# Causal attention with layer normalisation and a top-two routed MLP

A Trainium2 kernel in raw Bass, and a series of changes to it. Each change is traced through the code, then its result is given.

Stage 1 walks four batches of 128-row tiles: PE forms scores, turned probabilities and products in PSUM banks, ACT takes exponentials and rounded high parts, DVE takes low parts, row statistics and residuals, Pool doubles the residual, and SP moves rows between HBM and the four-slot `tok` ring. Most matrix operands are kept as a high and a low float32r part, and `split_product` adds three of the four partial products. Stage 2 takes the normalised rows back from `x1_scratch` in groups of 512 through the two slots of `x1_in`; DVE transposes them into `x1t_f`, ACT rounds them into `x1t_hi`, and PE, ACT, DVE and Pool run the router and the MLP. Stage-2 buffers reuse the SBUF of stage 1, with `not_yet_free` as a spacer in front of `h1_hi`. Only counted semaphores order the engines and the DMA queues.

## The inputs

The reference program's inputs, by name, type and shape:

~~~text
L0_attn_x: float32 [4, 2048, 512]
L0_attn_qkv: float32 [512, 1536]
L0_attn_o_proj: float32 [512, 512]
L0_attn_gamma: float32 [512]
L0_attn_beta: float32 [512]
L0_ffn_w1: float32 [512, 512]
L0_ffn_w3: float32 [512, 512]
L0_ffn_w2: float32 [512, 512]
L0_ffn_wr: float32 [8, 512]
~~~

## The kernel

This version passes the check below. Parts that the changes do not touch are left out, as marked.

~~~python
from contextlib import ExitStack
import concourse.bass as bass
from concourse import mybir
from concourse.alu_op_type import AluOpType as ALU
F32 = mybir.dt.float32
F32R = mybir.dt.float32r
BF16 = mybir.dt.bfloat16
U32 = mybir.dt.uint32
ACT = mybir.ActivationFunctionType
AX = mybir.AxisListType
P = 128
D = 512
DC = D // P
EPS = 1e-5
MASKED = -3.0e38
E = 8
TOP_K = 2
DMA = 16
def attention_mlp(nc, x, wq_t, wk_t, wv_t, wo, gamma, beta, w1_t, w3_t, w2_t, wr_t, out):
    B, S = 4, x.shape[0] // 4
    TILES = S // P
    GROUP = 4
    GROUPS = TILES // GROUP
    SCALE = float(D) ** -0.5
    def chunks(t):
        return t // GROUP + 1
    def key_start(t, c):
        return GROUP * P * c - (P if c == chunks(t) - 1 and t % GROUP == 0 and t else 0)
    def width(t, c):
        return (key_start(t, c + 1) if c + 1 < chunks(t) else (t + 1) * P) - key_start(t, c)
    SLOTS = 4
    USES = TILES // SLOTS
    BEFORE = [sum(chunks(u) for u in range(t)) for t in range(TILES + 1)]
    CHUNKS = BEFORE[TILES]
    x1_scratch = nc.dram_tensor("x1_scratch", [B * S, D], F32, kind="Internal").ap()
    with ExitStack() as whole:
        def sb(name, shape, dt=F32, ctx=whole):
            return ctx.enter_context(nc.sbuf_tensor(name, shape, dt))
        def sem(name):
            return whole.enter_context(nc.semaphore(name))
        psum = whole.enter_context(nc.psum_tensor("psum", [P, 8, 512], F32))
        ident = sb("ident", [P, P])
        ident_bf = sb("ident_bf", [P, P], BF16)
        mask_bf = sb("mask_bf", [P, P], BF16)
        unused = sb("unused", [P, 1])
        minus_half = sb("minus_half", [P, 2])
        gamma_sb = sb("gamma_sb", [P, DC])
        beta_sb = sb("beta_sb", [P, DC])
        stage01 = ExitStack()
        whole.enter_context(stage01)
        m_hi = sb("m_hi", [P, DC, D], F32R)
        m_lo = sb("m_lo", [P, DC, D], F32R)
        wvo_hi = sb("wvo_hi", [P, DC, D], F32R)
        wvo_lo = sb("wvo_lo", [P, DC, D], F32R)
        w1_hi, w1_lo, w3_hi, w3_lo = m_hi, m_lo, wvo_hi, wvo_lo
        xin = sb("xin", [P, 2, D])
        stats = sb("stats", [P, 4, 6])
        meanvar = sb("meanvar", [P, 4, 2])
        eps = sb("eps", [P, 2])
        minus_one = sb("minus_one", [P, 2])
        var_eps = sb("var_eps", [P, 4])
        minus_mean = sb("minus_mean", [P, 4])
        rstd = sb("rstd", [P, 4])
        shift = sb("shift", [P, 4])
        xt_hi = sb("xt_hi", [P, DC, S], F32R, stage01)
        xt_lo = sb("xt_lo", [P, DC, S], F32R, stage01)
        affine = sb("affine", [P, 512], F32, stage01)
        tok = sb("tok", [P, SLOTS, D], F32, stage01)
        rowmax4 = sb("rowmax4", [P, 4], F32, stage01)
        rowmax = sb("rowmax", [P, 1], F32, stage01)
        bias = sb("bias", [P, 2], F32, stage01)
        sums4 = sb("sums4", [P, 2, 4], F32, stage01)
        rowsum = sb("rowsum", [P, 1], F32, stage01)
        rinv = sb("rinv", [P, 2], F32, stage01)
        setup = ExitStack()
        raw = [sb(f"raw{i}", [P, DC, D], F32, setup) for i in range(4)]
        raw_hi = [sb(f"raw_hi{i}", [P, DC, D], F32R, setup) for i in range(4)]
        raw_lo = [sb(f"raw_lo{i}", [P, DC, D], F32R, setup) for i in range(4)]
        setup.close()
        v_hi = sb("v_hi", [P, TILES, D], F32R, stage01)
        v_lo = sb("v_lo", [P, TILES, D], F32R, stage01)
        g_hi = sb("g_hi", [P, DC, GROUP * P], F32R, stage01)
        g_lo = sb("g_lo", [P, DC, GROUP * P], F32R, stage01)
        probs = sb("probs", [P, S], F32, stage01)
        pt_hi = sb("pt_hi", [P, 2, GROUP * P], F32R, stage01)
        pt_lo = sb("pt_lo", [P, 2, GROUP * P], F32R, stage01)
        stage01.close()
        TURN0 = 4
        ATTN = 6
        XBANK = 7
        consts_memset = sem("consts_memset")
        consts_ready = sem("consts_ready")
        small_consts_ready = sem("small_consts_ready")
        affine_loaded = sem("affine_loaded")
        PARTS = (slice(0, 1), slice(1, DC))
        weights_loaded = [[sem(f"weights_loaded{i}_{part}") for part in range(2)] for i in range(4)]
        weights_hi = sem("weights_hi")
        weights_split = sem("weights_split")
# ... lines 99 to 105 left out
        xt_hi_ready = sem("xt_hi_ready")
        xt_ready = sem("xt_ready")
        g_projected = sem("g_projected")
        g_hi_ready = sem("g_hi_ready")
        g_ready = sem("g_ready")
        v_projected = sem("v_projected")
        v_hi_ready = sem("v_hi_ready")
        v_ready = sem("v_ready")
        scores_ready = sem("scores_ready")
        bias_ready = sem("bias_ready")
        probs_ready = sem("probs_ready")
        probs_turned = sem("probs_turned")
        pt_hi_ready = sem("pt_hi_ready")
        pt_ready = sem("pt_ready")
        pv_done = sem("pv_done")
        res_loaded = [sem(f"res_loaded{i}") for i in range(SLOTS)]
        res_doubled = sem("res_doubled")
        attn_read = sem("attn_read")
        x1_ready = sem("x1_ready")
        x1_stored = [sem(f"x1_stored{i}") for i in range(SLOTS)]
        out_ready = sem("out_ready")
        out_stored = [sem(f"out_stored{i}") for i in range(SLOTS)]
        x_variance = sem("x_variance")
        x_rstd = sem("x_rstd")
        x_shift = sem("x_shift")
        variance_ready = sem("variance_ready")
        rstd_ready = sem("rstd_ready")
        shift_ready = sem("shift_ready")
        own = sem("own")
        PAIRS = TILES // 2
        FIRST_PAIRS = 3
        PEELED = 2
        XUNITS = 4
        def turn_bank(n):
            return TURN0 + n % 2
        TURNS = []
        for t in range(TILES):
            if t < GROUP:
                TURNS.append(("v", t))
            if t % GROUP == GROUP - 1 and t + 1 < TILES:
                TURNS += [("v", t + 1 + j) for j in range(GROUP)]
            TURNS += [("p", t, c) for c in range(chunks(t))]
        def turn_use(t, c):
            return TURNS.index(("p", t, c))
        def v_use(tile):
            return TURNS.index(("v", tile))
        NG = B * S // (GROUP * P)
        stage2 = ExitStack()
        whole.enter_context(stage2)
        x1_in = sb("x1_in", [P, 2, DC, GROUP * P], F32, stage2)
        x1t_hi = sb("x1t_hi", [P, DC, GROUP * P], F32R, stage2)
        x1t_lo = sb("x1t_lo", [P, DC, GROUP * P], F32R, stage2)
        x1t_f = sb("x1t_f", [P, DC, GROUP * P], F32, stage2)
        wr_s = sb("wr_s", [P, DC, P], F32R, stage2)
        gates_s = sb("gates_s", [P, GROUP, P], F32R, stage2)
        h2_hi = sb("h2_hi", [P, 2, D], F32R, stage2)
        h2_lo = sb("h2_lo", [P, 2, D], F32R, stage2)
        wr_raw = sb("wr_raw", [P, DC, E], F32, stage2)
        taken = 2 * GROUP * D + 3 * DC * GROUP * P + DC * P + GROUP * P + 4 * D + DC * E
        sb("not_yet_free", [P, 2 * DC * S - taken + (1 + SLOTS) * D + 64], F32, stage2)
        h1_hi = sb("h1_hi", [P, DC, GROUP * P], F32R, stage2)
        h1_lo = sb("h1_lo", [P, DC, GROUP * P], F32R, stage2)
        act_f = sb("act_f", [P, 2, D], F32, stage2)
        logits_t = sb("logits_t", [P, GROUP * P], F32, stage2)
        fold_rows = sb("fold_rows", [P, P], F32, stage2)
        expert_f = sb("expert_f", [P, GROUP, E], F32, stage2)
        euler = sb("euler", [P, GROUP, E], F32, stage2)
        logits = sb("logits", [P, GROUP, E], F32, stage2)
        lmax = sb("lmax", [P, GROUP], F32, stage2)
        shifted = sb("shifted", [P, GROUP, E], F32, stage2)
        expo = sb("expo", [P, GROUP, E], F32, stage2)
        esum = sb("esum", [P, GROUP], F32, stage2)
# ... lines 178 to 197 left out
        LOGIT = 4
        LOGIT_T = 5
        ACC = 7
        FINAL = 6
# ... lines 202 to 241 left out
        def fold_bank(n):
            return n if n < 7 else 3
        def h2_bank(n):
            return (n + 2) % 4
        def split_product(pe, bank, ws, w_lo, ms, m_lo_, first, last, n=512):
            o = psum[:, bank, 0:n]
            pe.matmul(o, ws, ms, start=first, stop=False, skip_group_check=True)
            pe.matmul(o, w_lo, ms, start=False, stop=False, skip_group_check=True)
            return pe.matmul(o, ws, m_lo_, start=False, stop=last, skip_group_check=True)
        QUADRANTS, LANES = 4, 32
        LOADS = QUADRANTS * DMA
        def load_x1(engine, slot, first_row):
            rows_of = x1_scratch[bass.ds(first_row, GROUP * P), :].rearrange("(t j) (c q i) -> q j c t i", j=LANES, q=QUADRANTS, i=LANES)
            for q in range(QUADRANTS):
                engine.dma_start(x1_in[q * LANES:(q + 1) * LANES, slot].rearrange("j c (t i) -> j c t i", i=LANES),
                                 rows_of[q]).then_inc(x1_loaded[slot], DMA)
        block = whole.enter_context(nc.Block())
        start_at_one = [*out_stored, out_ready, shift_ready, xt_ready, affine_ready, probs_turned, pv_done, probs_ready, pt_ready,
                        attn_read, h2_ready, h1_hi_ready, h2_hi_ready, logits_copied]
        @block.sync
        def _(sp):
            for s in start_at_one:
                sp.sem_inc(s, 1)
            weights = [w.rearrange("(c p) n -> p c n", p=P) for w in (wq_t, wk_t, wv_t, wo)]
            for pair in range(2):
                for part, c in enumerate(PARTS):
                    for i in (2 * pair, 2 * pair + 1):
                        sp.dma_start(raw[i][:, c, :], weights[i][:, c, :]).then_inc(weights_loaded[i][part], DMA)
                if pair == 0:
                    sp.dma_start(gamma_sb[:], gamma).then_inc(affine_loaded, DMA)
                    sp.dma_start(beta_sb[:], beta).then_inc(affine_loaded, DMA)
            def store_x1(b, t):
                sp.wait_ge(x1_ready, b * TILES + t + 1)
                sp.dma_start(x1_scratch[bass.ds(b * S + t * P, P), :], tok[:, t % SLOTS, :]).then_inc(x1_stored[t % SLOTS], DMA)
            def store_out(b, t):
                sp.wait_ge(out_ready, 1 + b * TILES + t + 1)
                sp.dma_start(out[bass.ds(b * S + t * P, P), :], tok[:, t % SLOTS, :]).then_inc(out_stored[t % SLOTS], DMA)
            def tile(b, t, before=True):
                slot = t % SLOTS
                sp.wait_ge(out_stored[slot], 1 + (b * USES + t // SLOTS) * DMA)
                sp.dma_start(tok[:, slot, :], x[bass.ds(b * S + t * P, P), :]).then_inc(res_loaded[slot], DMA)
                if t >= 2:
                    store_x1(b, t - 2)
                elif before:
                    store_x1(b - 1, TILES + t - 2)
                if t >= 3:
                    store_out(b, t - 3)
                elif before:
                    store_out(b - 1, TILES + t - 3)
            for t in range(3):
                tile(0, t, before=False)
            with sp.Fori(0, B - 1) as b:
                for t in range(3, TILES):
                    tile(b, t)
                for t in range(3):
                    tile(b + 1, t)
            for t in range(3, TILES):
                tile(B - 1, t)
            for t in range(TILES - 2, TILES):
                store_x1(B - 1, t)
            for t in range(TILES - 3, TILES - 1):
                store_out(B - 1, t)
            for i in range(SLOTS):
                sp.wait_ge(x1_stored[i], B * USES * DMA)
            sp.wait_ge(pv_done, 1 + B * CHUNKS)
            sp.dma_start(w2_sb[:], w2_t.rearrange("(c p) n -> p c n", p=P)).then_inc(w2_loaded, DMA)
            sp.dma_start(rows[:], x1_scratch[0:E, :]).then_inc(rows_loaded, DMA)
            with sp.Fori(1, NG // 2) as h:
                for s in range(2):
                    sp.wait_ge(x1_turned, (2 * h - 1 + s) * DC)
                    load_x1(sp, s, (2 * h + s) * (GROUP * P))
            store_out(B - 1, TILES - 1)
            sp.wait_ge(rows_ready, 1)
            for i in range(SLOTS):
                sp.wait_ge(out_stored[i], 1 + B * USES * DMA)
            sp.dma_start(out[0:E, :], rows_out[:]).then_inc(rows_stored, DMA)
            sp.wait_ge(rows_stored, DMA)
        @block.gpsimd
        def _(pool):
# ... lines 321 to 341 left out
            def norm_x(b, pair):
                n = b * PAIRS + pair
                pool.wait_ge(x_variance, n + 1)
                scale_and_shift(2, 4, x_rstd, n * 3, x_shift)
# ... lines 346 to 351 left out
            def tile(b, t, last=False, before=True):
                g, k = t // GROUP, t % GROUP
                pool.wait_ge(res_loaded[t % SLOTS], (b * USES + t // SLOTS + 1) * DMA)
                y = tok[:, t % SLOTS, :]
                pool.tensor_tensor(y, y, y, ALU.add).then_inc(res_doubled, 1)
                if k == 3 and g + 2 < GROUPS:
                    norm_x(b, 2 * (g + 2))
                if k == 3 and g + 2 == GROUPS and not last:
                    norm_x(b + 1, 0)
                if t:
                    norm_behind(b, t - 1, z=2 if before or t > 1 else 1)
                elif before:
                    norm_behind(b - 1, TILES - 1)
                if t == TILES - 1 and not last:
                    norm_x(b + 1, 2)
                if k == 0 and g + 1 < GROUPS:
                    norm_x(b, 2 * (g + 1) + 1)
                if t == TILES - 2 and not last:
                    norm_x(b + 1, 1)
            def batch(b, last):
                for t in range(PEELED, TILES):
                    tile(b, t, last)
                if not last:
                    for t in range(PEELED):
                        tile(b + 1, t)
# ... lines 377 to 382 left out
            batch(B - 1, True)
            pool.wait_ge(scores_ready, B * CHUNKS)
            for buffer in (wr_s, gates_s, h2_hi, h2_lo):
                pool.memset(buffer[:].bitcast(F32), 0.0).then_inc(zeros_ready, 1)
            pool.wait_ge(pv_done, 1 + B * CHUNKS)
            pool.memset(fold_rows[:], 0.0).then_inc(fold_memset, 1)
            pool.wait_ge(fold_memset, 1)
# ... lines 390 to 399 left out
            def exp(i):
                pool.wait_ge(logits_shifted, i + 1)
                pool.tensor_tensor(expo[:], euler[:], shifted[:], ALU.pow).then_inc(exp_ready, 1)
# ... lines 403 to 409 left out
        def _(act):
            def weights_to_hi(pair, chunks_=range(DC)):
                for c in chunks_:
                    for i in (2 * pair, 2 * pair + 1):
                        act.wait_ge(weights_loaded[i][min(c, 1)], DMA)
                        act.activation(raw_hi[i][:, c, :], raw[i][:, c, :], ACT.Copy).then_inc(weights_hi, 1)
            def fold_to_hi(pair):
                for n in range(pair * DC, (pair + 1) * DC):
                    act.wait_ge(fold_done, n + 1)
                    act.activation((m_hi, wvo_hi)[pair][:, n % DC, :], psum[:, fold_bank(n), :], ACT.Copy).then_inc(fold_hi, 1)
            def load_x(b, pair):
                for slot in range(2):
                    act.dma_start(xin[:, slot, :], x[bass.ds(b * S + (2 * pair + slot) * P, P), :]).then_inc(x_loaded[slot], DMA)
            def turn_x(b, g, u, more=True):
                n = g * XUNITS + u
# ... lines 425 to 436 left out
            def project_g(b, g):
                for j in range(DC):
                    act.wait_ge(g_projected, b * (GROUPS * DC) + g * DC + j + 1)
                    act.activation(g_hi[:, j, :], psum[:, j, :], ACT.Copy).then_inc(g_hi_ready, 1)
            def normalise(slot, o, y):
                return act.activation(o, y, ACT.Identity, bias=shift[:, slot:slot + 1], scale=rstd[:, slot:slot + 1])
            def norm_x(b, pair):
                act.wait_ge(x_shift, b * PAIRS + pair + 1)
                normalise(2, xin[:, 0, :], xin[:, 0, :])
                normalise(3, xin[:, 1, :], xin[:, 1, :]).then_inc(x_normed, 1)
            def norm_behind(b, t, slots=(0, 1)):
# ... lines 448 to 451 left out
                if 1 in slots:
                    slot = (t - 1) % SLOTS
                    act.wait_ge(x1_stored[slot], (b * USES + (t - 1) // SLOTS + 1) * DMA)
                    y = tok[:, slot, :]
                    normalise(1, y, y).then_inc(out_ready, 1)
            def project_v(b, tile):
                act.wait_ge(v_projected, b * TILES + tile + 1)
                act.activation(v_hi[:, tile, :], psum[:, turn_bank(v_use(tile)), :], ACT.Copy).then_inc(v_hi_ready, 1)
            def exp(b, t, c):
# ... lines 461 to 463 left out
                if t:
                    overlap = [u for u in range(chunks(t - 1)) if key_start(t - 1, u) < at + w]
                    act.wait_ge(probs_turned, 1 + b * CHUNKS + BEFORE[t - 1] + overlap[-1] + 1)
                act.activation(probs[:, at:at + w], psum[:, c, 0:w], ACT.Exp, bias=bias[:, t % 2:t % 2 + 1],
                               scale=SCALE, accum_out=sums4[:, t % 2, c:c + 1]).then_inc(probs_ready, 1)
            def exp_first(b):
                act.wait_ge(bias_ready, (b + 1) * TILES + 1)
                act.wait_ge(probs_turned, 1 + b * CHUNKS + BEFORE[TILES - 1] + 1)
                w = width(0, 0)
                act.activation(probs[:, 0:w], psum[:, 0, 0:w], ACT.Exp, bias=bias[:, 0:1],
                               scale=SCALE, accum_out=sums4[:, 0, 0:1]).then_inc(probs_ready, 1)
            def turn_probs(b, t, c):
                n = BEFORE[t] + c
                act.wait_ge(probs_turned, 1 + b * CHUNKS + n + 1)
                act.wait_ge(pv_done, 1 + b * CHUNKS + max(n - 1, 0))
                w = width(t, c)
                act.activation(pt_hi[:, n % 2, 0:w], psum[:, turn_bank(turn_use(t, c)), 0:w], ACT.Copy).then_inc(pt_hi_ready, 1)
            def load_w13(j):
                for n in (j, j + 1):
                    w = (w1_t, w3_t)[n // DC]
                    act.dma_start(xin[:, n % 2, :], w[n % DC * P:(n % DC + 1) * P, :]).then_inc(w13_loaded[n % 2], DMA)
            def split_w13(j):
                for n in (j, j + 1):
                    act.wait_ge(w13_loaded[n % 2], (n // 2 + 1) * DMA)
                    act.activation((w1_hi, w3_hi)[n // DC][:, n % DC, :], xin[:, n % 2, :], ACT.Copy).then_inc(w13_hi, 1)
            def tile(b, t, last=False, before=True):
# ... lines 490 to 540 left out
                    project_v(b + 1, 0)
                if t == 0 and before:
                    norm_behind(b - 1, TILES - 1)
                from_tile = TILES - 1 - GROUP
                if last and from_tile <= t < TILES - 1:
                    split_w13(2 * (t - from_tile))
                if last and from_tile - 1 <= t < TILES - 2:
                    if t >= from_tile:
                        act.wait_ge(w13_split, 2 * (t - from_tile) + 2)
                    load_w13(2 * (t - from_tile) + 2)
                if last and t == TILES - 2:
                    act.wait_ge(scores_ready, B * CHUNKS)
                    for i in range(SLOTS):
                        act.wait_ge(x1_stored[i], 2 * GROUP // SLOTS * DMA)
                    for i in range(2):
                        load_x1(act, i, i * GROUP * P)
                    act.dma_start(wr_raw[:], wr_t.rearrange("(c p) n -> p c n", p=P)).then_inc(wr_loaded, DMA)
            def batch(b, last):
                for t in range(PEELED, TILES):
                    tile(b, t, last)
                if not last:
                    for t in range(PEELED):
                        tile(b + 1, t)
            load_x(0, 0)
            weights_to_hi(0, range(1))
            norm_x(0, 0)
            weights_to_hi(0, range(1, 2))
            act.wait_ge(affine_loaded, 2 * DMA)
            turn_x(0, 0, 0)
            weights_to_hi(0, range(2, 3))
# ... lines 571 to 588 left out
            def round_x1(i, c):
                act.wait_ge(x1_turned, i * DC + c + 1)
                act.activation(x1t_hi[:, c, :], x1t_f[:, c, :], ACT.Copy).then_inc(x1t_hi_ready, 1)
            def silu(bank, n, hi, done):
                act.activation(act_f[:, n % 2, :], psum[:, bank, :], ACT.Silu)
                act.activation(hi, psum[:, bank, :], ACT.Silu).then_inc(done, 1)
# ... lines 595 to 629 left out
        def _(dve):
            def carry_wait():
                dve.memset(unused[:], 0.0)
# ... lines 633 to 643 left out
            FIRST_OWN = FIRST_PAIRS + 1 + 8
            OWN = PAIRS + TILES + TILES * 3 + (TILES - GROUP)
            count, last_own = [0], [0]
            at_batch = [0]
            def mine(instruction):
                instruction.then_inc(own, 1)
                count[0] += 1
                dve.wait_ge(own, at_batch[0] * OWN + count[0])
# ... lines 652 to 659 left out
            def norm_x(b, pair):
                for s in range(2):
                    dve.wait_ge(x_loaded[s], b * (TILES // 2 * DMA) + (pair + 1) * DMA)
                statistics(lambda s: xin[:, s - 2, :], 2, 4, x_variance)
            def split_x(b, g, u):
                at = (GROUP * g + 2 * (u // 2)) * P
                c = 2 * (u % 2)
                n = b * (GROUPS * XUNITS) + g * XUNITS + u + 1
                value = affine[:].rearrange("p (k n) -> p k n", k=2)
                dve.wait_ge(affine_ready, 1 + n)
                dve.tensor_copy(xt_hi[:, c:c + 2, at:at + 256], value).then_inc(xt_hi_ready, 1)
                dve.wait_ge(xt_hi_ready, n)
                dve.tensor_tensor(xt_lo[:, c:c + 2, at:at + 256], value, xt_hi[:, c:c + 2, at:at + 256],
                                  ALU.subtract).then_inc(xt_ready, 1)
            def split_g(b, g):
                for j in range(DC):
                    dve.wait_ge(g_hi_ready, b * (GROUPS * DC) + g * DC + j + 1)
                    dve.tensor_tensor(g_lo[:, j, :], psum[:, j, :], g_hi[:, j, :], ALU.subtract).then_inc(g_ready, 1)
            def split_v(b, tile):
                dve.wait_ge(v_hi_ready, b * TILES + tile + 1)
                dve.tensor_tensor(v_lo[:, tile, :], psum[:, turn_bank(v_use(tile)), :], v_hi[:, tile, :],
                                  ALU.subtract).then_inc(v_ready, 1)
            def split_probs(b, t, c):
                n, w = BEFORE[t] + c, width(t, c)
                dve.wait_ge(pt_hi_ready, b * CHUNKS + n + 1)
                dve.tensor_tensor(pt_lo[:, n % 2, 0:w], psum[:, turn_bank(turn_use(t, c)), 0:w],
                                  pt_hi[:, n % 2, 0:w], ALU.subtract).then_inc(pt_ready, 1)
            def chunk_max(b, t, c):
                dve.wait_ge(scores_ready, b * CHUNKS + BEFORE[t] + c + 1)
                return dve.tensor_reduce((rowmax if chunks(t) == 1 else rowmax4)[:, c:c + 1], psum[:, c, 0:width(t, c)], AX.X, ALU.max)
            def row_bias(b, t):
# ... lines 691 to 694 left out
            def row_sum(b, t):
                dve.wait_ge(probs_ready, 1 + b * CHUNKS + BEFORE[t + 1])
                mine(dve.tensor_reduce(rowsum[:], sums4[:, t % 2, 0:chunks(t)], AX.X, ALU.add))
                mine(dve.reciprocal(rinv[:, t % 2:t % 2 + 1], rowsum[:]))
            def residual(b, t):
                dve.wait_ge(pv_done, 1 + b * CHUNKS + BEFORE[t + 1])
                dve.wait_ge(res_doubled, b * TILES + t + 1)
                y = tok[:, t % SLOTS, :]
                dve.scalar_tensor_tensor(out=y, in0=psum[:, ATTN, :], scalar=rinv[:, t % 2:t % 2 + 1], in1=y,
                                         op0=ALU.mult, op1=ALU.add).then_inc(attn_read, 1)
            def norm_behind(b, t, a=0, z=2):
# ... lines 706 to 708 left out
                if a == 0:
                    dve.wait_ge(attn_read, 1 + b * TILES + t + 1)
                statistics(lambda s: tok[:, (t - s) % SLOTS, :], a, z, variance_ready)
            def split_w13(j):
                for n in (j, j + 1):
# ... lines 714 to 716 left out
            def tile(b, t, last=False, before=True):
                g, k = t // GROUP, t % GROUP
                more = g + 1 < GROUPS
                if t:
                    residual(b, t - 1)
                if t + 1 < TILES:
                    for c in range(chunks(t + 1) - 1):
                        chunk_max(b, t + 1, c)
                split_probs(b, t, 0)
                if more and k == 0:
                    split_x(b, g + 1, 0)
                if t + 1 < TILES:
                    row_bias(b, t + 1)
                row_sum(b, t)
                if chunks(t) > 1:
                    split_probs(b, t, 1)
                if more and k == 0:
                    split_x(b, g + 1, 1)
                if more and k == 2:
                    split_x(b, g + 1, 2)
                if t == TILES - 2 and not last:
                    split_x(b + 1, 0, 0)
                if t == TILES - 1 and not last:
                    split_x(b + 1, 0, 2)
                if k == 3 and g + 2 < GROUPS:
                    norm_x(b, 2 * (g + 2))
                if k == 3 and g + 2 == GROUPS and not last:
                    norm_x(b + 1, 0)
                if t:
                    norm_behind(b, t - 1, z=2 if before or t > 1 else 1)
                elif before:
                    norm_behind(b - 1, TILES - 1)
                if t + 1 < GROUP:
                    split_v(b, t + 1)
                if t == TILES - 2 and not last:
                    split_x(b + 1, 0, 1)
                if t == TILES - 1 and not last:
                    split_x(b + 1, 0, 3)
                if chunks(t) > 2:
                    split_probs(b, t, 2)
                if t == TILES - 1 and not last:
                    split_g(b + 1, 0)
                if chunks(t) > 3:
                    split_probs(b, t, 3)
                if t == TILES - 1 and last:
                    split_wr()
                if more and k == 2:
                    split_x(b, g + 1, 3)
                    split_v(b, GROUP * (g + 1))
                    split_g(b, g + 1)
                    for j in range(1, GROUP):
                        split_v(b, GROUP * (g + 1) + j)
                if more and k == 0:
                    norm_x(b, 2 * (g + 1) + 1)
                if t == TILES - 2 and not last:
                    norm_x(b + 1, 1)
                from_tile = TILES - 1 - GROUP
                if last and from_tile <= t < TILES - 1:
                    split_w13(2 * (t - from_tile))
            def batch(b, last):
                at_batch[0] = b
                count[0] = FIRST_OWN
                for t in range(PEELED, TILES):
                    tile(b, t, last)
                if last:
                    split_first_x1()
                    residual(b, TILES - 1)
                    norm_behind(b, TILES - 1)
                    last_own[0] = count[0]
                else:
                    row_bias(b + 1, 0)
                    norm_x(b + 1, 2)
                    residual(b, TILES - 1)
                    split_v(b + 1, 0)
                    for t in range(PEELED):
                        tile(b + 1, t)
                    assert count[0] == FIRST_OWN + OWN
            def split_wr():
                dve.wait_ge(zeros_ready, 4)
                dve.wait_ge(wr_loaded, DMA)
                dve.tensor_copy(wr_s[:, :, 0:E], wr_raw[:]).then_inc(wr_hi, 1)
                dve.wait_ge(wr_hi, 1)
                dve.tensor_tensor(wr_s[:, :, E:2 * E], wr_raw[:], wr_s[:, :, 0:E], ALU.subtract).then_inc(wr_split, 1)
            def turn_x1(slot, c):
                dve.transpose(x1t_f[:, c, :], x1_in[:, slot, c, :]).then_inc(x1_turned, 1)
            def split_first_x1():
                dve.wait_ge(x1_loaded[0], LOADS)
                for c in range(DC):
                    turn_x1(0, c)
                for c in range(DC):
                    dve.wait_ge(x1t_hi_ready, c + 1)
                    dve.tensor_tensor(x1t_lo[:, c, :], x1t_f[:, c, :], x1t_hi[:, c, :], ALU.subtract).then_inc(x1t_ready, 1)
            norm_x(0, 0)
            weights_to_lo(0, range(2))
            split_x(0, 0, 0)
            weights_to_lo(0, range(2, 3))
            split_x(0, 0, 1)
            weights_to_lo(0, range(3, DC))
            norm_x(0, 1)
            weights_to_lo(1, range(2))
            fold_to_lo(0)
# ... lines 818 to 832 left out
            ROUTE = 15
            def group(i, last, parity, loads):
                count = [0]
                def mine(instruction):
                    instruction.then_inc(rown, 1)
                    count[0] += 1
                    dve.wait_ge(rown, i * ROUTE + count[0])
                def spread(a):
                    return a.unsqueeze(2).to_broadcast([P, GROUP, E])
                def split_x1(c):
                    dve.wait_ge(x1t_hi_ready, (i + 1) * DC + c + 1)
                    dve.tensor_tensor(x1t_lo[:, c, :], x1t_f[:, c, :], x1t_hi[:, c, :], ALU.subtract).then_inc(x1t_ready, 1)
                def split_h2(n):
                    dve.wait_ge(h2_hi_ready, 1 + i * 4 + n + 1)
                    dve.tensor_tensor(h2_lo[:, n % 2, :], act_f[:, n % 2, :], h2_hi[:, n % 2, :], ALU.subtract).then_inc(h2_ready, 1)
                def split_h1(n):
                    dve.wait_ge(h1_hi_ready, 1 + i * 4 + n + 1)
                    dve.tensor_tensor(h1_lo[:, n, :], act_f[:, n % 2, :], h1_hi[:, n, :], ALU.subtract).then_inc(h1_ready, 1)
                dve.wait_ge(logits_product, i + 1)
                dve.tensor_copy(logits_t[:], psum[:, LOGIT, :]).then_inc(logits_copied, 1)
                split_h1(0)
                dve.wait_ge(logits_turned, i + 1)
                halves = psum[:, LOGIT_T, :].rearrange("p (t e) -> p t e", e=P)
                mine(dve.tensor_copy(logits[:], halves[:, :, 0:E]))
                mine(dve.tensor_tensor(logits[:], logits[:], halves[:, :, E:2 * E], ALU.add))
                mine(dve.tensor_reduce(lmax[:], logits[:], AX.X, ALU.max))
                dve.tensor_tensor(shifted[:], logits[:], spread(lmax[:]), ALU.subtract).then_inc(logits_shifted, 1)
                split_h1(1)
                split_h1(2)
                dve.wait_ge(exp_ready, i + 1)
                mine(dve.tensor_reduce(esum[:], expo[:], AX.X, ALU.add))
                mine(dve.reciprocal(erec[:], esum[:]))
                mine(dve.tensor_tensor(route[:], expo[:], spread(erec[:]), ALU.mult))
                carry_wait()
                for t in range(GROUP):
                    largest = dve.max(best[:, t, :], route[:, t, :])
                mine(largest)
                carry_wait()
                for t in range(GROUP):
                    at = dve.max_index(best_at[:, t, :], best[:, t, :], route[:, t, :])
                mine(at)
# ... lines 874 to 877 left out
                mine(one_hot)
                mine(dve.tensor_tensor(picked[:], chosen[:, 0], chosen[:, 1], ALU.add))
                mine(dve.tensor_tensor(kept[:], route[:], picked[:], ALU.mult))
                mine(dve.tensor_reduce(ksum[:], kept[:], AX.X, ALU.add))
                mine(dve.reciprocal(krec[:], ksum[:]))
                dve.wait_ge(gated, i * 4 + 1)
                mine(dve.tensor_tensor(gate_f[:], kept[:], spread(krec[:]), ALU.mult))
                assert count[0] == ROUTE, count[0]
                dve.tensor_copy(gates_s[:, :, 0:E], gate_f[:]).then_inc(gates_ready, 1)
                dve.wait_ge(gates_ready, 2 * i + 1)
                dve.tensor_tensor(gates_s[:, :, E:2 * E], gate_f[:], gates_s[:, :, 0:E], ALU.subtract).then_inc(gates_ready, 1)
                if not last:
                    dve.wait_ge(x1_loaded[1 - parity], loads)
                    dve.wait_ge(x1t_ready, i * DC + DC)
                    for c in range(DC):
                        turn_x1(1 - parity, c)
                    split_x1(0)
                    split_x1(1)
                for n in range(GROUP):
                    if n == 3 and not last:
                        split_x1(2)
                        split_x1(3)
                    split_h2(n)
            with dve.Fori(0, NG // 2 - 1) as h:
                group(2 * h, False, 0, h * LOADS + LOADS)
                group(2 * h + 1, False, 1, h * LOADS + 2 * LOADS)
            group(NG - 2, False, 0, NG // 2 * LOADS)
            at_batch[0], count[0] = B - 1, last_own[0]
            norm_behind(B, 0, 1, 2)
            group(NG - 1, True, 1, 0)
            dve.wait_ge(rows_loaded, DMA)
            dve.wait_ge(rows_product, 1)
            done = NG * ROUTE
# ... lines 911 to 920 left out
        def _(pe):
# ... lines 922 to 944 left out
            def project_g(b, g, first=False):
                pe.wait_ge(probs_ready, 1 + b * CHUNKS + BEFORE[GROUP * g])
                at = slice(GROUP * g * P, GROUP * (g + 1) * P)
                for half in range(2):
# ... lines 949 to 966 left out
            def free_turn_bank(b, n):
                if n < 2:
                    pe.wait_ge(pt_ready, 1 + b * CHUNKS)
                elif TURNS[n - 2][0] == "v":
                    pe.wait_ge(v_ready, b * TILES + TURNS[n - 2][1] + 1)
                else:
                    _, t, c = TURNS[n - 2]
                    pe.wait_ge(pt_ready, 1 + b * CHUNKS + BEFORE[t] + c + 1)
            def score(b, t, c):
                pe.wait_ge(probs_ready, 1 + b * CHUNKS + (min(BEFORE[t - 1] + c + 1, BEFORE[t]) if t else 0))
                w = width(t, c)
                q = slice(t % GROUP * P, (t % GROUP + 1) * P)
                keys = slice(key_start(t, c), key_start(t, c) + w)
                for k in range(DC):
# ... lines 981 to 984 left out
                    if k == 0 and c == chunks(t) - 1:
                        pe.matmul(psum[:, c, w - P:w], ident_bf[:], mask_bf[:], start=False, stop=False, skip_group_check=True)
                last.then_inc(scores_ready, 1)
            def turn_probs(b, t, c):
                n = turn_use(t, c)
                pe.wait_ge(probs_ready, 1 + b * CHUNKS + BEFORE[t] + c + 1)
                free_turn_bank(b, n)
                for k in range(width(t, c) // P):
# ... lines 993 to 995 left out
            def attend(b, t, c):
                n = BEFORE[t] + c
                if c == 0:
                    pe.wait_ge(attn_read, 1 + b * TILES + t)
                    if t < GROUP or t % GROUP == 0:
                        pe.wait_ge(v_ready, b * TILES + (t + 1 if t < GROUP else t + GROUP))
                pe.wait_ge(pt_ready, 1 + b * CHUNKS + n + 1)
                blocks = width(t, c) // P
                for k in range(blocks):
# ... lines 1005 to 1009 left out
            def tile(b, t, last=False, before=True):
                g, k = t // GROUP, t % GROUP
                more = g + 1 < GROUPS
                if t + 1 < TILES:
                    for c in range(chunks(t + 1) - 1):
                        score(b, t + 1, c)
                turn_probs(b, t, 0)
                if more and k == 0:
                    turn_x(b, g + 1, 0)
                if t + 1 < TILES:
                    score(b, t + 1, chunks(t + 1) - 1)
                if more and k == 0:
                    turn_x(b, g + 1, 1)
                if more and k == 2:
                    turn_x(b, g + 1, 2)
                if t == TILES - 2 and not last:
                    turn_x(b + 1, 0, 0)
                if t == TILES - 1 and not last:
                    turn_x(b + 1, 0, 2)
                if t + 1 < GROUP:
                    project_v(b, t + 1)
                for c in range(chunks(t)):
                    if c + 1 < chunks(t):
                        turn_probs(b, t, c + 1)
                    if more and k == 2 and c == chunks(t) - 1:
                        turn_x(b, g + 1, 3)
                    if c == 1 and t == TILES - 2 and not last:
                        turn_x(b + 1, 0, 1)
                    if c == 1 and t == TILES - 1 and not last:
                        turn_x(b + 1, 0, 3)
                    attend(b, t, c)
                    if c == 1 and t == TILES - 1 and not last:
                        project_g(b + 1, 0)
                    if c == 2 and t == TILES - 1 and not last:
                        score(b + 1, 0, 0)
                if more and k == 2:
                    project_v(b, GROUP * (g + 1))
                    project_g(b, g + 1)
                    for j in range(1, GROUP):
                        project_v(b, GROUP * (g + 1) + j)
            def batch(b, last):
                for t in range(PEELED, TILES):
                    tile(b, t, last)
                if not last:
                    project_v(b + 1, 0)
                    for t in range(PEELED):
                        tile(b + 1, t)
# ... lines 1057 to 1079 left out
            def group(i):
                pe.wait_ge(logits_copied, 1 + i)
                for c in range(DC):
                    pe.wait_ge(x1t_ready, i * DC + c + 1)
                    pe.matmul(psum[:, LOGIT, :], wr_s[:, c, :], x1t_hi[:, c, :], start=(c == 0), stop=False)
                    last = pe.matmul(psum[:, LOGIT, :], wr_s[:, c, :], x1t_lo[:, c, :], start=False, stop=(c == DC - 1))
# ... lines 1086 to 1110 left out
                gate(i, 2)
            pe.wait_ge(probs_ready, 1 + B * CHUNKS)
            pe.wait_ge(zeros_ready, 4)
            pe.matmul(psum[:, ACC, :], gates_s[:, 0, :], h2_hi[:, 0, :], start=True, stop=False, skip_group_check=True)
# ... lines 1115 to 1126 left out
            for c in range(DC):
                pe.matmul(psum[:, c, 0:P], acc_sb[:, c * P:(c + 1) * P], fold_rows[:], start=True, stop=True).then_inc(acc_turned, 1)
            pe.wait_ge(w2_loaded, DMA)
            for c in range(DC):
                pe.wait_ge(acc_t_ready, c + 1)
                last = pe.matmul(psum[:, FINAL, :], acc_t[:, c, :], w2_sb[:, c, :], start=(c == 0), stop=(c == DC - 1))
            last.then_inc(rows_product, 1)
def kernel(L0_attn_x, L0_attn_qkv, L0_attn_o_proj, L0_attn_gamma, L0_attn_beta, L0_ffn_w1, L0_ffn_w3, L0_ffn_w2, L0_ffn_wr):
# ... lines 1135 to 1154 left out
    args = [nc.dram_tensor(k, a.shape, mybir.dt.from_np(a.dtype), kind="ExternalInput").ap() for k, a in arrays.items()]
    out = nc.dram_tensor("out_dram", arrays["in_x"].shape, F32, kind="ExternalOutput").ap()
# ... lines 1157 to 1160 left out
~~~

## The check

Each version is built for the chip and then run in the instruction-level simulator with its race detector on. The run must end, and the outputs must be finite and agree with the reference within bounds. A version can fail by a data race (a PSUM bank conflict among them), a semaphore race, a deadlock, NaN or inf, wrong values, a read of memory that it has not written, or a refusal by the build. The simulator fills memory that was never written with NaN and refuses most reads of bytes that still belong to an earlier tile.

## Change 1, to the kernel above

~~~diff
--- before.py
+++ after.py
@@ -162,7 +162,7 @@
         h2_lo = sb("h2_lo", [P, 2, D], F32R, stage2)
         wr_raw = sb("wr_raw", [P, DC, E], F32, stage2)
         taken = 2 * GROUP * D + 3 * DC * GROUP * P + DC * P + GROUP * P + 4 * D + DC * E
-        sb("not_yet_free", [P, 2 * DC * S - taken + (1 + SLOTS) * D + 64], F32, stage2)
+        sb("not_yet_free", [P, 2 * DC * S - taken + (1 + SLOTS) * D], F32, stage2)
         h1_hi = sb("h1_hi", [P, DC, GROUP * P], F32R, stage2)
         h1_lo = sb("h1_lo", [P, DC, GROUP * P], F32R, stage2)
         act_f = sb("act_f", [P, 2, D], F32, stage2)
@@ -297,6 +297,11 @@
                     tile(b + 1, t)
             for t in range(3, TILES):
                 tile(B - 1, t)
+            sp.wait_ge(scores_ready, B * CHUNKS)
+            for i in range(SLOTS):
+                sp.wait_ge(x1_stored[i], 2 * GROUP // SLOTS * DMA)
+            for i in range(2):
+                load_x1(sp, i, i * GROUP * P)
             for t in range(TILES - 2, TILES):
                 store_x1(B - 1, t)
             for t in range(TILES - 3, TILES - 1):
~~~

The change cuts 64 floats from `not_yet_free`, moving `h1_hi` and the buffers after it, and has SP also load both `x1_in` slots while the ACT loads remain. Two things are to be checked: whether `x1_loaded` at its awaited count means that no write to that `x1_in` slot is outstanding, and whether every stage-2 buffer now over `rowmax4` to `rinv` is written only after their last use.

`LOADS` is 4 * 16 = 64: one `load_x1` call issues four DMAs into one slot, each adding 16 to `x1_loaded[slot]`. ACT still calls `load_x1(act, i, i * GROUP * P)` for both slots in the last batch, and SP now issues the same loads into the same bytes. Both wait on `scores_ready` and `x1_stored`; neither waits on `x1_loaded`. The Trainium skill's DMA page gives only a waited completion semaphore as order between DMAs, so the two writes to `x1_in` race. The chip is harmed as well: the doubled loads bring `x1_loaded[0]` to 128, which is exactly what `h * LOADS + 2 * LOADS` awaits at h = 0, so DVE can turn slot 0 before group 2 is in it.

`not_yet_free` now ends where `tok` ends, so `h1_hi` alone covers `rowmax4` to `rinv`, last read in `residual(b, TILES - 1)`. `h1_hi` belongs to the groups, and PE's `group(0)` awaits, before its first matmul, `x1t_ready`, which follows `turn_x1` and `x1_loaded`. The two `x1_in` writes await nothing from a group, so their race is met first.

Verdict: it fails with a data race.

Result: the version failed with a data race.

~~~text
RaceCondition: Single-core race (core 0)
WRITE(x1_in) without proper synchronization with prior op WRITE(x1_in) that updates x1_loaded0 to 16, but this WRITE only waited on x1_loaded0 >= 0. Both are SDMA packets (numbered per (queue, engine) ring, over the whole run, in the order their producers registered them): prior is packets on HWDGE queue of Activation (qActDynamicHW) engines 0,1,2,3,4,5,6,7,8,9,10,11,12,13,14,15 (#72 on engine 0); current is packets on HWDGE queue of SP (qSPDynamicHW) engines 0,1,2,3,4,5,6,7,8,9,10,11,12,13,14,15 (#197 on engine 0): different DMA queues, and nothing but a waited semaphore orders packets across [cut]
[cut]
~~~

## Change 2, to the kernel above

This one passes the check and is taken as given; later changes start from it.

~~~diff
--- before.py
+++ after.py
@@ -30,6 +30,7 @@
         return (key_start(t, c + 1) if c + 1 < chunks(t) else (t + 1) * P) - key_start(t, c)
     SLOTS = 4
     USES = TILES // SLOTS
+    ROW_SCALARS = 6 * 8
     BEFORE = [sum(chunks(u) for u in range(t)) for t in range(TILES + 1)]
     CHUNKS = BEFORE[TILES]
     x1_scratch = nc.dram_tensor("x1_scratch", [B * S, D], F32, kind="Internal").ap()
@@ -62,16 +63,16 @@
         minus_mean = sb("minus_mean", [P, 4])
         rstd = sb("rstd", [P, 4])
         shift = sb("shift", [P, 4])
-        xt_hi = sb("xt_hi", [P, DC, S], F32R, stage01)
-        xt_lo = sb("xt_lo", [P, DC, S], F32R, stage01)
-        affine = sb("affine", [P, 512], F32, stage01)
-        tok = sb("tok", [P, SLOTS, D], F32, stage01)
         rowmax4 = sb("rowmax4", [P, 4], F32, stage01)
         rowmax = sb("rowmax", [P, 1], F32, stage01)
         bias = sb("bias", [P, 2], F32, stage01)
         sums4 = sb("sums4", [P, 2, 4], F32, stage01)
         rowsum = sb("rowsum", [P, 1], F32, stage01)
         rinv = sb("rinv", [P, 2], F32, stage01)
+        xt_hi = sb("xt_hi", [P, DC, S], F32R, stage01)
+        xt_lo = sb("xt_lo", [P, DC, S], F32R, stage01)
+        affine = sb("affine", [P, 512], F32, stage01)
+        tok = sb("tok", [P, SLOTS, D], F32, stage01)
         setup = ExitStack()
         raw = [sb(f"raw{i}", [P, DC, D], F32, setup) for i in range(4)]
         raw_hi = [sb(f"raw_hi{i}", [P, DC, D], F32R, setup) for i in range(4)]
@@ -152,6 +153,7 @@
         NG = B * S // (GROUP * P)
         stage2 = ExitStack()
         whole.enter_context(stage2)
+        sb("row_scalars", [P, ROW_SCALARS], F32, stage2)
         x1_in = sb("x1_in", [P, 2, DC, GROUP * P], F32, stage2)
         x1t_hi = sb("x1t_hi", [P, DC, GROUP * P], F32R, stage2)
         x1t_lo = sb("x1t_lo", [P, DC, GROUP * P], F32R, stage2)
@@ -162,7 +164,7 @@
         h2_lo = sb("h2_lo", [P, 2, D], F32R, stage2)
         wr_raw = sb("wr_raw", [P, DC, E], F32, stage2)
         taken = 2 * GROUP * D + 3 * DC * GROUP * P + DC * P + GROUP * P + 4 * D + DC * E
-        sb("not_yet_free", [P, 2 * DC * S - taken + (1 + SLOTS) * D + 64], F32, stage2)
+        sb("not_yet_free", [P, 2 * DC * S - taken + (1 + SLOTS) * D], F32, stage2)
         h1_hi = sb("h1_hi", [P, DC, GROUP * P], F32R, stage2)
         h1_lo = sb("h1_lo", [P, DC, GROUP * P], F32R, stage2)
         act_f = sb("act_f", [P, 2, D], F32, stage2)
@@ -297,6 +299,11 @@
                     tile(b + 1, t)
             for t in range(3, TILES):
                 tile(B - 1, t)
+            sp.wait_ge(scores_ready, B * CHUNKS)
+            for i in range(SLOTS):
+                sp.wait_ge(x1_stored[i], 2 * GROUP // SLOTS * DMA)
+            for i in range(2):
+                load_x1(sp, i, i * GROUP * P)
             for t in range(TILES - 2, TILES):
                 store_x1(B - 1, t)
             for t in range(TILES - 3, TILES - 1):
@@ -550,10 +557,6 @@
                     load_w13(2 * (t - from_tile) + 2)
                 if last and t == TILES - 2:
                     act.wait_ge(scores_ready, B * CHUNKS)
-                    for i in range(SLOTS):
-                        act.wait_ge(x1_stored[i], 2 * GROUP // SLOTS * DMA)
-                    for i in range(2):
-                        load_x1(act, i, i * GROUP * P)
                     act.dma_start(wr_raw[:], wr_t.rearrange("(c p) n -> p c n", p=P)).then_inc(wr_loaded, DMA)
             def batch(b, last):
                 for t in range(PEELED, TILES):
@@ -752,8 +755,15 @@
                     split_x(b + 1, 0, 1)
                 if t == TILES - 1 and not last:
                     split_x(b + 1, 0, 3)
+                if t == TILES - 1 and last:
+                    dve.wait_ge(x1_loaded[0], LOADS)
+                    turn_x1(0, 0)
+                    turn_x1(0, 1)
                 if chunks(t) > 2:
                     split_probs(b, t, 2)
+                if t == TILES - 1 and last:
+                    turn_x1(0, 2)
+                    turn_x1(0, 3)
                 if t == TILES - 1 and not last:
                     split_g(b + 1, 0)
                 if chunks(t) > 3:
@@ -800,9 +810,6 @@
             def turn_x1(slot, c):
                 dve.transpose(x1t_f[:, c, :], x1_in[:, slot, c, :]).then_inc(x1_turned, 1)
             def split_first_x1():
-                dve.wait_ge(x1_loaded[0], LOADS)
-                for c in range(DC):
-                    turn_x1(0, c)
                 for c in range(DC):
                     dve.wait_ge(x1t_hi_ready, c + 1)
                     dve.tensor_tensor(x1t_lo[:, c, :], x1t_f[:, c, :], x1t_hi[:, c, :], ALU.subtract).then_inc(x1t_ready, 1)
@@ -857,7 +864,15 @@
                 mine(dve.tensor_tensor(logits[:], logits[:], halves[:, :, E:2 * E], ALU.add))
                 mine(dve.tensor_reduce(lmax[:], logits[:], AX.X, ALU.max))
                 dve.tensor_tensor(shifted[:], logits[:], spread(lmax[:]), ALU.subtract).then_inc(logits_shifted, 1)
+                if not last:
+                    dve.wait_ge(x1_loaded[1 - parity], loads)
+                    dve.wait_ge(x1t_ready, i * DC + DC)
+                    turn_x1(1 - parity, 0)
+                    turn_x1(1 - parity, 1)
                 split_h1(1)
+                if not last:
+                    turn_x1(1 - parity, 2)
+                    turn_x1(1 - parity, 3)
                 split_h1(2)
                 dve.wait_ge(exp_ready, i + 1)
                 mine(dve.tensor_reduce(esum[:], expo[:], AX.X, ALU.add))
@@ -887,10 +902,6 @@
                 dve.wait_ge(gates_ready, 2 * i + 1)
                 dve.tensor_tensor(gates_s[:, :, E:2 * E], gate_f[:], gates_s[:, :, 0:E], ALU.subtract).then_inc(gates_ready, 1)
                 if not last:
-                    dve.wait_ge(x1_loaded[1 - parity], loads)
-                    dve.wait_ge(x1t_ready, i * DC + DC)
-                    for c in range(DC):
-                        turn_x1(1 - parity, c)
                     split_x1(0)
                     split_x1(1)
                 for n in range(GROUP):
~~~

## Change 3, on top of change 2

~~~diff
--- before.py
+++ after.py
@@ -153,7 +153,6 @@
         NG = B * S // (GROUP * P)
         stage2 = ExitStack()
         whole.enter_context(stage2)
-        sb("row_scalars", [P, ROW_SCALARS], F32, stage2)
         x1_in = sb("x1_in", [P, 2, DC, GROUP * P], F32, stage2)
         x1t_hi = sb("x1t_hi", [P, DC, GROUP * P], F32R, stage2)
         x1t_lo = sb("x1t_lo", [P, DC, GROUP * P], F32R, stage2)
~~~

The change deletes the `row_scalars` reservation, so `x1_in` and all later stage-2 buffers start 48 floats lower. Two things are to be checked: whether `h1_hi` is written only after the last use of the end of `tok` that it now covers, and whether the first `load_x1` writes come after the last use of every row scalar, such as `sums4` and `rinv`, that `x1_in` now covers.

Through `not_yet_free`, stage 2 now spans 2 * DC * S + 5 * D floats, the size of `xt_hi`, `xt_lo`, `affine` and `tok` without the scalars in front, so `h1_hi` starts over the end of `tok` slot 3. That slot holds the last tile, whose second normalisation is `norm_behind(B, 0, 1, 2)`: (0 - 1) % 4 = 3. It runs after `group(NG - 2, ...)`, while `split_h1(0)` of group 0 already awaits a written `h1_hi[:, 0, :]`. This is a fault, but one inside the groups.

`x1_in` now begins at `rowmax4`, and the 2048 floats of its slot 0 cover all six scalars. SP fills it once `scores_ready` reaches B * CHUNKS and each `x1_stored` reaches 32. PE issues the last `score` in its tile `TILES - 2`, before that tile's `attend` calls. `residual(b, TILES - 2)` awaits the `pv_done` of those calls, then reads `rinv`, and DVE issues it before `dve.wait_ge(x1_loaded[0], LOADS)`. Nothing orders SP's write against that read, so row data can replace `rinv`. This happens before any group starts, so it is met first.

Verdict: it fails with a data race.

Result: the version failed with a data race.

~~~text
RaceCondition: Single-core race (core 0)
READ(rinv) without proper synchronization with prior op WRITE(x1_in) that updates x1_loaded0 to 16, but this READ only waited on x1_loaded0 >= 0. The prior op is SDMA packets on HWDGE queue of SP (qSPDynamicHW) engines 0,1,2,3,4,5,6,7,8,9,10,11,12,13,14,15 (#197 on engine 0).
Prior Instruction I-457 :  SP DMACopy wait:S[x1_stored3]>=32 out=[dt.float32@x1_in_set:[[4096, 32], [32, 64], [1, 32]]] in=[dt.float32@x1_scratch_set:[[128, 128], [16384, 16], [1, 32]]] queue=qSPDynamicHW mode=Copy oob_is_err=True cce_op=AluOpType.bypass single_packet=False ant_dge_precooked=False  update:S[x1_loaded0]+=16
[cut]
~~~

## Change 4, on top of change 2

~~~diff
--- before.py
+++ after.py
@@ -864,15 +864,7 @@
                 mine(dve.tensor_tensor(logits[:], logits[:], halves[:, :, E:2 * E], ALU.add))
                 mine(dve.tensor_reduce(lmax[:], logits[:], AX.X, ALU.max))
                 dve.tensor_tensor(shifted[:], logits[:], spread(lmax[:]), ALU.subtract).then_inc(logits_shifted, 1)
-                if not last:
-                    dve.wait_ge(x1_loaded[1 - parity], loads)
-                    dve.wait_ge(x1t_ready, i * DC + DC)
-                    turn_x1(1 - parity, 0)
-                    turn_x1(1 - parity, 1)
                 split_h1(1)
-                if not last:
-                    turn_x1(1 - parity, 2)
-                    turn_x1(1 - parity, 3)
                 split_h1(2)
                 dve.wait_ge(exp_ready, i + 1)
                 mine(dve.tensor_reduce(esum[:], expo[:], AX.X, ALU.add))
@@ -902,6 +894,10 @@
                 dve.wait_ge(gates_ready, 2 * i + 1)
                 dve.tensor_tensor(gates_s[:, :, E:2 * E], gate_f[:], gates_s[:, :, 0:E], ALU.subtract).then_inc(gates_ready, 1)
                 if not last:
+                    dve.wait_ge(x1_loaded[1 - parity], loads)
+                    dve.wait_ge(x1t_ready, i * DC + DC)
+                    for c in range(DC):
+                        turn_x1(1 - parity, c)
                     split_x1(0)
                     split_x1(1)
                 for n in range(GROUP):
~~~

The change moves the four `turn_x1` calls in `group`, with their two waits, from around `split_h1(1)` to after the `gates_s` writes. Two things are to be checked: whether `round_x1` and SP's `x1_in` reloads can wait for the later `x1_turned` without a cycle among the engines, and whether `x1t_f` is overwritten only after the current group's readers have finished.

SP's loop loads group 2h + s after `x1_turned` reaches (2h - 1 + s) * 4. Group 2 needs 4, which the last tile's turns supply before `group(0)`, and DVE wants it only in `group(1)`. In general a load of group j needs turns through group j - 2, made in `group(j - 3)`, and is wanted in `group(j - 1)`; SP's loop has no other wait. ACT's `round_x1` for group i + 1 needs turns that DVE now issues after `split_h1(1)` and `split_h1(2)`. The printed kernel's `group` has the same lines in the same order, with the same ACT, PE and Pool lines for a group. That kernel ends, so ACT's strictly FIFO queue holds the awaited `silu` calls ahead of that `round_x1`, and no circle forms.

`x1t_f` is read by ACT in `round_x1` and by DVE in `split_x1`, which first awaits `x1t_hi_ready`. `split_first_x1` adds 4 to `x1t_ready`, and each `group` but the last adds 4 for its successor. `dve.wait_ge(x1t_ready, i * DC + DC)` moves with the turns, so both readers of all four chunks of group i have finished before `turn_x1` writes.

Verdict: it passes the check.

Result: the version passed the check.
